# A change to a kernel

A Trainium2 kernel in raw Bass. Each change is traced through the code before it is run; then its result is given, and at the end why.

## The inputs

The reference program's inputs, by name, type and shape:

~~~text
x: float32 [32, 32, 512]
ctx_1024: float32 [32, 257, 512]
mask_BxS2_bf0: bool [32, 257]
L0_xattn_Wq: float32 [512, 1024]
L0_xattn_bq: float32 [1024]
L0_xattn_Wk: float32 [512, 1024]
L0_xattn_bk: float32 [1024]
L0_xattn_Wv: float32 [512, 1024]
L0_xattn_bv: float32 [1024]
L0_xattn_Wo: float32 [1024, 512]
L0_xattn_bo: float32 [512]
L0_attn_w_qkv: float32 [3072, 512]
L0_attn_w_gate: float32 [1024, 512]
L0_attn_w_out: float32 [512, 1024]
L0_ffn_gate_w: float32 [64, 512]
L0_ffn_w_gate: float32 [64, 384, 512]
L0_ffn_w_up: float32 [64, 384, 512]
L0_ffn_w_down: float32 [64, 512, 384]
L1_xattn_Wq: float32 [1024, 512]
L1_xattn_bq: float32 [1024]
L1_xattn_Wk: float32 [1024, 512]
L1_xattn_bk: float32 [1024]
L1_xattn_Wv: float32 [1024, 512]
L1_xattn_bv: float32 [1024]
L1_xattn_Wo: float32 [512, 1024]
L1_xattn_bo: float32 [512]
L1_attn_Wq: float32 [512, 512]
L1_attn_Wk: float32 [512, 512]
L1_attn_Wv: float32 [512, 512]
L1_attn_Wo: float32 [512, 512]
L1_ffn_W_experts: float32 [8, 512, 512]
L1_ffn_b_experts: float32 [8, 512]
L1_ffn_W_router: float32 [8, 512]
L1_ffn_b_router: float32 [8]
~~~

## The kernel

This version passes the check below. Parts that the changes do not touch are left out, as marked.

~~~python
import itertools
from contextlib import ExitStack, contextmanager
import concourse.bass as bass
from concourse import mybir
F32 = mybir.dt.float32
BF16 = mybir.dt.bfloat16
I32 = mybir.dt.int32
U32 = mybir.dt.uint32
U8 = mybir.dt.uint8
ALU = mybir.AluOpType
ACT = mybir.ActivationFunctionType
AX = mybir.AxisListType
P = 128
B, S, D = 32, 32, 512
TILES = B * S // P
SEQS = P // S
KD = D // P
NCTX = 257
TAIL = NCTX - S
H = 16
DH = 64
HD = H * DH
BANK = 512
EXPERTS, TOPK, CAP, INTER = 64, 8, 128, 384
# ... lines 25 to 46 left out
class Count:
# ... lines 48 to 51 left out
    def value(self, back=0):
        n = self.n - back
        return n if self.i is None else self.i * self.per + n
# ... lines 55 to 76 left out
class Attention:
    def __init__(self, name, dh, loads, cross=False, gated=False, rope=False):
        self.name, self.dh, self.loads = name, dh, loads
        self.cross, self.gated, self.rope = cross, gated, rope
        self.width = H * dh
        self.halves = self.width // BANK
# ... lines 83 to 85 left out
        self.by_act = {"xattn0": (), "attn0": ("q", "k", "gate"), "attn1": ("v",)}[name]
# ... lines 87 to 93 left out
def build(nc, t):
    with ExitStack() as ctx:
        def sb(name, words, dt=F32):
            return ctx.enter_context(nc.sbuf_tensor(name, [P, words], dt))[:, :]
        def sem(name):
            return ctx.enter_context(nc.semaphore(name))
# ... lines 100 to 109 left out
        psum = ctx.enter_context(nc.psum_tensor("psum", [P, 8 * BANK], F32))[:, :]
        bank = [psum[:, n * BANK:(n + 1) * BANK] for n in range(8)]
        PROJ, SCORE, TP = 0, 2, 6
        W = KD * HD
        wq0, wk0, wv0, wo0 = carve(arena, 0, W, W, W, W)
# ... lines 115 to 134 left out
        (iota128,) = carve(work, 14080, CAP)
# ... lines 136 to 148 left out
        oT1 = qT1
        (alibi,) = carve(work, 2 * D, H * S)
        (xn2T, router1, brouter, iota8, ebase, blockno, blockrow, tri1, ones1, bexp, eqk) = carve(
            arena, 24576, D, KD * EXPERTS1, EXPERTS1, EXPERTS1, EXPERTS1, BLOCKS1 * EXPERTS1, BLOCKS1, P // 2, P // 2, D,
            TILES * TOPK1 * EXPERTS1)
        (xgk0, xgk1, xgk2, xgk3, xgkT0, xgkT1, yk0, yk1, yk2, wmat) = carve(
            work, 9480, D, D, D, D, D, D, D, D, D, TILES * S)
        (share,) = carve(arena, 0, TILES * TOPK1 * EXPERTS1)
        xgk, xgkT, yk, wT = [xgk0, xgk1, xgk2, xgk3], [xgkT0, xgkT1], [yk0, yk1, yk2], xn[:, 0:TILES * S]
        yg = list(carve(arena, 0, *[D] * (SPARSE * TOPK1)))
        (zeros,) = carve(work, 13900, D)
        tri1, ones1 = tri1.bitcast(BF16), ones1.bitcast(BF16)
        def some(n, at=[0]):
            at[0] += n
            assert at[0] <= 1240, at
            return small[:, at[0] - n:at[0]]
        stats, mv, var, half, root, step = some(6), some(2), some(1), some(1), some(1), some(1)
        mean1, root1 = some(TILES), some(TILES)
        negmax, total, inv, restp = some(H), some(H), some(H), some(H)
        blockmask, causal, rshare = some(S), some(S), some(TILES)
        keymask = some(TILES * S)
        keymask_u8 = some(TILES * S // 4)
        top, rsum, rinv = some(1), some(1), some(1)
        gidx, sidx, wslot = carve(keymask_u8, 2 * H, ROUND, ROUND, ROUND)
        fidx, empty, zero, held = some(1), some(1), some(1), some(1)
        ctok, crow, negc = some(H), some(H), some(SEQS)
        sums, pcol = restp[:, 0:SEQS], some(4)
        w12, slots1 = some(TILES * TOPK1), some(TILES * TOPK1)
        slots1 = slots1.bitcast(U32)
        logit1, prob1, ranked1, chosen1, place1 = (some(EXPERTS1) for _ in range(5))
        selb1, cumb1 = (some(EXPERTS1).bitcast(BF16)[:, 0:EXPERTS1] for _ in range(2))
        both1, place_all, ystart = some(TOPK1 * EXPERTS1), some(TILES * TOPK1), some(EXPERTS1)
        yslots1 = some(TILES * TOPK1).bitcast(U32)
        pair1 = some(TOPK1)
        filled, upto0, upto1 = some(EXPERTS1), some(2 * EXPERTS1), some(2 * EXPERTS1)
        passed, blocke, blocks_ = wmat[:, 0:BLOCKS1 * EXPERTS1], some(BLOCKS1), some(BLOCKS1)
        wfrom, rowfrom = some(BLOCKS1).bitcast(I32), some(BLOCKS1).bitcast(I32)
        xn_d = nc.dram_tensor("xn_rows", (B * S, D), F32, kind="Internal").ap()
        x_d = nc.dram_tensor("x_rows", (B * S, D), F32, kind="Internal").ap()
        xs_d = nc.dram_tensor("expert_rows", (ROWS1, D), F32, kind="Internal").ap()
        y_d = nc.dram_tensor("expert_results", (BLOCKS1 * P, D), F32, kind="Internal").ap()
# ... lines 190 to 196 stand in the diff
                                         "tables1", "experts1")}
        s_ctxh, s_tail_used = sem("ctx_head_loaded"), sem("ctx_tail_summed")
        s_tail = [sem("ctx_tail_even_loaded"), sem("ctx_tail_odd_loaded")]
        s_vrw_d, s_vrw = sem("rest_rows_written"), sem("rest_rows_loaded")
        s_ready = sem("small_tables_ready")
        s_xn = sem("xn_ready")
        s_proj, s_proj_free = sem("projection_full"), sem("projection_taken")
        s_tp, s_tp_free = sem("transposed_full"), sem("transposed_taken")
        s_s, s_sm, s_p = sem("scores_full"), sem("scores_masked"), sem("probs_ready")
        s_gate = sem("gate_ready")
        s_e, s_pt = sem("exponentials_ready"), sem("probs_turned")
        s_o, s_o_ready = sem("output_full"), sem("output_ready")
        s_end = {n: sem("finished_" + n) for n in ("xattn0", "attn0", "moe0", "xattn1", "attn1")}
        s_out = sem("stored")
        s_xn_d, s_x_d, s_x_back = sem("xn_rows_written"), sem("x_rows_written"), [sem("x_tile0_back"), sem("x_back")]
        s_logit, s_exp, s_sel = sem("logits_ready"), sem("routing_exp_ready"), sem("choice_ready")
        s_ew = [sem(f"expert_weights_{j}") for j in range(SLOTS)]
        s_onehot, s_idx, s_slot = sem("onehot_ready"), sem("slots_full"), sem("slots_ready")
        s_gather = [sem("gathered_even"), sem("gathered_odd")]
        s_xgt, s_xgt_free = sem("slots_turned"), sem("slots_turned_taken")
        s_g, s_gu, s_gtanh, s_h = sem("gate_full"), sem("up_full"), sem("expert_tanh_ready"), sem("hidden_ready")
        s_y, s_y_ready = sem("down_full"), sem("down_ready")
        s_scatter = sem("scattered")
        s_onehotT, s_late = sem("late_onehot_ready"), sem("late_rows_full")
        s_ctxT = [sem("ctx_columns_even"), sem("ctx_columns_odd")]
        s_ctxr = [sem("ctx_rows_even"), sem("ctx_rows_odd")]
        s_held = sem("held")
        s_unfilled, s_notes, s_noted_d, s_noted = sem("slots_unfilled"), sem("notes_ready"), sem("notes_written"), sem("notes_loaded")
        s_pcol, s_plast_d, s_plast = sem("last_key_ready"), sem("last_key_probs_written"), [sem("last_key_probs_even"), sem("last_key_probs_odd")]
        s_wmat, s_final = sem("expert_shares_ready"), sem("tile_final")
        s_xr = sem("routed_rows_normalised")
        s_xn2, s_sel1, s_place1 = sem("rows_normalised"), sem("choice1_ready"), sem("places_ready")
        s_zeros, s_cleared, s_scat1 = sem("zeros_ready"), sem("expert_rows_cleared"), sem("expert_rows_scattered")
        s_table, s_whole, s_yplace = sem("block_table_ready"), sem("last_tile_final"), sem("result_places_ready")
        s_xg1 = [sem(f"block_rows_{j}") for j in range(AHEAD)]
        s_y1 = [sem(f"block_results_stored_{j}") for j in range(3)]
        s_bias, s_bias_taken = sem("bias_full"), sem("bias_taken")
        s_yg = [sem(f"results_gathered_{j}") for j in range(SPARSE)]
        xattn0 = Attention("xattn0", DH, {"q": "q0", "k": "k0", "v": "v0", "out": "o0"}, cross=True)
        attn0 = Attention("attn0", DH, {"q": "qkv0", "gate": "gate0", "out": "out0"}, gated=True)
        attn1 = Attention("attn1", D // H, {"q": "aq1", "k": "ak1", "v": "av1", "out": "ao1"}, rope=True)
        weights = {(attn1, "q"): awq1, (attn1, "k"): awk1, (attn1, "v"): awv1, (attn1, "out"): awo1, (xattn0, "q"): wq0, (xattn0, "k"): wk0, (xattn0, "v"): wv0,
                   (xattn0, "out"): wo0, (attn0, "gate"): wgate0, (attn0, "out"): wout0}
        for n, which in enumerate("qkv"):
            weights[attn0, which] = wqkv0[:, n * W:(n + 1) * W]
# ... lines 242 to 260 left out
        def pe_turn_xn(pe, c, parts, banks=2):
# ... lines 262 to 264 left out
            for part in range(parts):
                def emit(to):
                    for j in range(n):
                        at = (part * n + j) * P
# ... lines 269 to 271 left out
        def turn_routed(pe, c, rows=xr):
            c.xr.add()
            wait(pe, s_xr, c.xr.value())
            for part in range(2):
                pe_transpose(pe, c, [rows[:, (part * 2 + j) * P:(part * 2 + j + 1) * P] for j in range(2)])
            return c.tp.value()
        def router_logits(pe, c, turned):
            wait(pe, s_tp_free, turned)
            def emit(to):
                for j in range(KD):
                    done = nc.tensor.matmul(to[:, 0:EXPERTS], xrT[:, j * P:(j + 1) * P],
                                            router0[:, j * EXPERTS:(j + 1) * EXPERTS], start=(j == 0), stop=(j == KD - 1))
                return done
            pe_project(pe, c, emit)
        def slot_positions(pe, c):
            c.sel.add()
            wait(pe, s_sel, c.sel.value())
            def emit(to):
                nc.tensor.matmul(to[:, 0:EXPERTS], tri, selb, start=True, stop=False)
                return nc.tensor.matmul(to[:, 0:EXPERTS], ones, cumb, start=False, stop=True)
            pe_project(pe, c, emit)
        def turn_rows(pe, c, i):
            c.xn2.add()
            wait(pe, s_xn2, c.xn2.value())
            for part in range(2):
                pe_transpose(pe, c, [xn2[:, i * D + (part * 2 + j) * P:i * D + (part * 2 + j + 1) * P] for j in range(2)])
            return c.tp.value()
        def choice_logits(pe, c, turned):
            wait(pe, s_tp_free, turned)
            def emit(to):
                for j in range(KD):
                    done = nc.tensor.matmul(to[:, 0:EXPERTS1], xn2T[:, j * P:(j + 1) * P],
                                            router1[:, j * EXPERTS1:(j + 1) * EXPERTS1], start=(j == 0), stop=(j == KD - 1))
                return done
            pe_project(pe, c, emit)
        def positions_in_experts(pe, c):
            c.sel1.add()
            wait(pe, s_sel1, c.sel1.value())
            def emit(to):
                nc.tensor.matmul(to[:, 0:EXPERTS1], tri1, selb1, start=True, stop=False)
                return nc.tensor.matmul(to[:, 0:EXPERTS1], ones1, cumb1, start=False, stop=True)
            pe_project(pe, c, emit)
        def attention_pe(pe, st, c, following=None, entered=False):
            def turn_xn():
                c.xn.add()
                wait(pe, s_xn, c.xn.value())
                n = KD // st.parts
# ... lines 319 to 325 stand in the diff
                    c.ctxh.add(16)
                    wait(pe, s_ctxh, c.ctxh.value())
                w = weights[st, which].rearrange("p (k n) -> p k n", k=KD)
                for half_ in range(st.halves):
                    def turned(to):
                        for n in range(4):
                            at = half_ * BANK + n * P
                            for j in range(KD):
                                done = nc.tensor.matmul(to[:, n * P:(n + 1) * P], w[:, j, at:at + P],
                                                        src[:, j * P:(j + 1) * P], start=(j == 0), stop=(j == KD - 1))
                        return done
                    def plain(to):
                        for j in range(KD):
# ... lines 339 to 344 stand in the diff
                wait(pe, s_tp_free, c.tp.value())
                project("q", first, st)
                project("k", first, st)
            def turn_rotated(src, taken):
                wait(pe, s_proj_free, taken)
                pe_transpose(pe, c, [src[:, j * P:(j + 1) * P] for j in range(4)])
                return pe, s_tp_free, c.tp.value()
            def rest_keys(taken):
                turn_rotated(q, taken)
                return turn_rotated(k, taken)
            def scores(turned):
                wait(*turned)
                wait(pe, s_o_ready, c.o.value())
                pe.nop(nofuse=True)
                for ch in range(st.chunks):
                    for r in range(st.rows):
                        rows = slice(r * st.dh, (r + 1) * st.dh)
                        for b in range(SEQS):
                            own = slice(ch * P + b * S, ch * P + (b + 1) * S)
                            done = nc.tensor.matmul(bank[SCORE + r][b * S:(b + 1) * S, ch * S:(ch + 1) * S],
                                                    qT[rows, own], kT[rows, own], start=True, stop=True)
                            if ch == st.chunks - 1 and b == SEQS - 1:
                                done.then_inc(s_s, 1)
            def second(first=False, rows=None):
                behind = c.tp.value() if st.gated else c.proj.value()
                for which in st.second:
                    project(which, first)
                    if which == "v" and rows is not None:
                        router_logits(pe, c, rows)
                return pe, s_tp_free if st.gated else s_proj_free, behind
            def values():
                c.pt.add()
                wait(pe, s_pt, c.pt.value())
                pe.nop(nofuse=True)
                for ch in range(st.chunks):
                    for b in range(SEQS):
                        own = slice(b * S, (b + 1) * S)
                        for r in range(st.rows):
                            h, n = ch * st.rows + r, r * st.chunks + ch
                            done = nc.tensor.matmul(bank[SCORE + b][r * st.dh:(r + 1) * st.dh, ch * S:(ch + 1) * S],
                                                    v[own, h * st.dh:(h + 1) * st.dh], pT[own, n * S:(n + 1) * S],
# ... lines 386 to 389 left out
            def project_out(halves=range(2)):
                wait(pe, s_o_ready, c.o.value())
                w = weights[st, "out"].rearrange("p (k n) -> p k n", k=st.chunks)
                for half_ in halves:
                    def emit(to):
                        for j in range(st.chunks):
                            done = nc.tensor.matmul(to[:, 0:D // 2], oT[:, j * P:(j + 1) * P],
                                                    w[:, j, half_ * D // 2:(half_ + 1) * D // 2],
# ... lines 398 to 428 left out
            def tile(rest=False, turn=True, route=None):
# ... lines 430 to 433 left out
                turned = second(rows=None if route is None else turn_routed(pe, c))
# ... lines 435 to 439 left out
                if turn:
                    turn_xn()
                project_out()
                if route is not None:
                    slot_positions(pe, c)
            def rotary():
                turn_xn()
# ... lines 447 to 450 left out
                turn_xn()
                scores(turned)
                pe.wait_ge(s_w[st.loads["out"]], 16)
                for i in range(TILES - 2):
                    queries_keys()
                    taken_q, taken_k = c.proj.value(1), c.proj.value()
                    values()
                    project("v")
                    turn_rotated(q, taken_q)
                    project_out(range(0, 1))
                    turned = turn_rotated(k, taken_k)
                    turn_xn()
                    if i == 1:
                        pe.wait_ge(s_w["tables1"], 16 * TABLES1)
                    if i >= 1:
                        rows = turn_rows(pe, c, i - 1)
                    project_out(range(1, 2))
                    if i >= 2:
                        positions_in_experts(pe, c)
                    scores(turned)
                    if i >= 1:
                        choice_logits(pe, c, rows)
                queries_keys()
                taken = c.proj.value()
                values()
                project("v")
                turned = rest_keys(taken)
                positions_in_experts(pe, c)
                rows = turn_rows(pe, c, TILES - 3)
                scores(turned)
                project_out()
                choice_logits(pe, c, rows)
                values()
                project_out()
                rows = turn_rows(pe, c, TILES - 2)
                positions_in_experts(pe, c)
                choice_logits(pe, c, rows)
                rows = turn_rows(pe, c, TILES - 1)
                positions_in_experts(pe, c)
                return rows
            if st.rope:
                return rotary()
            if not entered:
# ... lines 494 to 501 stand in the diff
                counts += [(c.ctxh, 16)]
            if st.gated:
                tile()
                pe.wait_ge(s_w["tables0"], 16 * TABLES0)
                with rounds(pe, TILES - 3, counts + [(c.xr, 1), (c.sel, 1)]):
                    tile(route=0)
                tile(turn=False, route=0)
                values()
                project_out()
                return
            with rounds(pe, TILES - 3, counts):
                tile()
            tile(rest=True)
            tile()
            queries_keys(True, following)
            values()
            project_out()
        def route_pe(pe, c):
            turned = turn_routed(pe, c)
            router_logits(pe, c, turned)
            turned = turn_routed(pe, c, xr_last)
            slot_positions(pe, c)
            router_logits(pe, c, turned)
            slot_positions(pe, c)
        def experts_pe(pe, c):
            def slots_of(e, r):
                wait(pe, s_onehot, ROUND * r + e + 1)
                wait(pe, s_slot, ROUND * r + e)
                info = slotinfo.rearrange("p (t e n) -> p t e n", t=SOUGHT, e=EXPERTS)
                for j in range(SOUGHT):
                    at = ROUND * r + e
                    if isinstance(at, int):
                        rhs = info[:, j, at, :]
                    else:
                        rhs = slotinfo[:, bass.ds(at * INFO + j * EXPERTS * INFO, INFO)]
                    done = nc.tensor.matmul(bank[7][:, 0:INFO], onehot[e % 2][:, j * CAP:(j + 1) * CAP], rhs,
                                            start=(j == 0), stop=(j == SOUGHT - 1))
                done.then_inc(s_idx, 1)
            def turn(e, r):
                wait(pe, s_gather[e % 2], 64 * r + 16 * (e // 2) + 16)
# ... lines 542 to 587 left out
        def cross_pe(pe, c):
            qpv = qp.rearrange("p (c b n) -> p c b n", c=KD, b=SEQS)
            utv = ut.rearrange("p (c h n) -> p c h n", c=KD, h=H)
            def project_q(behind):
                wait(pe, s_proj_free, c.proj.value(behind))
                w = wq1.rearrange("p (k n) -> p k n", k=KD)
                for half_ in range(2):
                    def emit(to):
                        for j in range(KD):
                            done = nc.tensor.matmul(to, xnT[:, j * P:(j + 1) * P], w[:, j, half_ * BANK:(half_ + 1) * BANK],
# ... lines 598 to 600 left out
            def turn_q(behind=0):
                for half_ in range(2):
                    wait(pe, s_proj_free, c.proj.value(behind + 1 - half_))
                    pe_transpose(pe, c, [q1[:, (half_ * 4 + j) * P:(half_ * 4 + j + 1) * P] for j in range(4)])
# ... lines 605 to 674 left out
            def out_heads(half_):
                w = wv1.rearrange("p (k n) -> p k n", k=KD)
                def emit(to):
                    for pair in range(half_ * 4, half_ * 4 + 4):
# ... lines 679 to 738 left out
        def moe1_pe(pe, c, turned):
# ... lines 740 to 760 left out
            def biases(group):
                pe.wait_ge(s_bias_taken, 4 * group)
                for r in range(4):
                    own = slice(r * S, (r + 1) * S)
# ... lines 765 to 775 left out
            pe.load(registers, wfrom[0:1, :])
# ... lines 777 to 800 left out
        def layernorm(dve, i, to=xn, ready=s_xn, written=lambda: None):
            xt = x[:, bass.ds(i * D, D)]
            dve.drain()
            nc.vector.bn_stats(stats, xt)
            dve.drain()
            nc.vector.bn_aggr(mv, stats)
            dve.drain()
            nc.vector.tensor_scalar(var, mv[:, 1:2], EPS, None, ALU.add)
            dve.drain()
            inverse_root(dve, var, root, step)
            written()
            nc.vector.tensor_scalar(to, xt, mv[:, 0:1], root, ALU.subtract, ALU.mult).then_inc(ready, 1)
# ... lines 813 to 831 left out
        def dve_take_xn(dve, c, parts, banks=2):
            n = D // parts
            for part in range(parts):
                dve_take(dve, c, lambda src: nc.vector.tensor_copy(xnT[:, part * n:(part + 1) * n], src[:, 0:n]), banks)
        def normalise_routed(dve, i):
            layernorm(dve, i, xr, s_xr, lambda: wait(dve, s_xn_d, i * 16))
        def normalise_last(dve):
            layernorm(dve, TILES - 1, xr_last, s_xr)
# ... lines 840 to 898 left out
        def normalise_rows(dve, i):
            layernorm(dve, i, xn2[:, bass.ds(i * D, D)], s_xn2)
# ... lines 901 to 937 left out
        def attention_dve(dve, st, c):
            def take(which, then=lambda: None):
                for half_ in range(st.halves):
                    part = slice(half_ * BANK, (half_ + 1) * BANK)
                    def rotated(src):
                        to, at = {"q": (q, 0), "k": (k, 2 * D)}[which]
                        cos, sin = rope[:, at:at + D], rope[:, at + D:at + 2 * D]
                        swapped = gT[:, 0:D] if which == "q" else gT[:, D:2 * D]
# ... lines 946 to 952 left out
                    def biased(src):
                        to, bias, scale = {"q": (qT, bq0, st.dh ** -0.5), "k": (kT, bk0, 1.0)}[which]
                        return nc.vector.scalar_tensor_tensor(
                            to[:, part].rearrange("p (n c) -> p n c", n=4), src.rearrange("p (n c) -> p n c", n=4), scale,
                            bias[:, 4 * half_:4 * half_ + 4].unsqueeze(2).broadcast_to([P, 4, P]), ALU.mult, ALU.add)
                    def value(src):
                        if st.cross:
                            return nc.vector.tensor_tensor(v[:, part], src, bv0[:, part], ALU.add)
                        return nc.vector.tensor_copy(v[:, part], src)
                    dve_take(dve, c, value if which == "v" else rotated if st.rope else biased)
                    then()
            def first(then=lambda: None):
                for which in "qk":
                    if which not in st.by_act:
                        take(which, then)
# ... lines 968 to 976 left out
            def add_to_x(i, half_):
                part = x[:, bass.ds(i * D + half_ * (D // 2), D // 2)]
                def op(src):
                    if st.gated:
                        return nc.vector.scalar_tensor_tensor(part, src[:, 0:D // 2], 0.5, part, ALU.mult, ALU.add)
                    return nc.vector.tensor_tensor(part, part, src[:, 0:D // 2], ALU.add)
                dve_take(dve, c, op)
                if st.cross:
                    dve.drain()
                    nc.vector.tensor_tensor(part, part, bo0[:, half_ * (D // 2):(half_ + 1) * (D // 2)], ALU.add)
            sv = s.rearrange("p (h n) -> p h n", h=H)
            def shift_scores(i=None):
                if st.cross:
# ... lines 990 to 994 left out
                src = psum[:, SCORE * BANK:(SCORE + st.rows) * BANK].rearrange("p (r n) -> p r n", r=st.rows)[:, :, 0:st.chunks * S]
                mask = alibi.rearrange("p (h n) -> p h n", h=H) if st.rope else (
                    blockmask if st.cross else causal).unsqueeze(1).broadcast_to([P, H, S])
# ... lines 998 to 1003 left out
                if st.cross:
                    nc.vector.tensor_scalar(restp, negmax, MASKED, None, ALU.add).then_inc(s_sm, 1)
            def turn_probs(i=None):
                c.e.add(2 if st.cross else 1)
# ... lines 1008 to 1010 left out
                if st.cross:
# ... lines 1012 to 1016 left out
                if st.cross:
# ... lines 1018 to 1025 left out
            def take_out():
                c.o.add(st.rows)
                wait(dve, s_o, c.o.value())
                src = psum[:, SCORE * BANK:(SCORE + SEQS) * BANK].rearrange("p (b n) -> p b n", b=SEQS)[:, :, 0:st.chunks * S]
# ... lines 1030 to 1044 left out
            def tile(i, ln=True, rest=False, tails=0, route=None):
                if route is not None:
                    normalise_routed(dve, route)
                to_sum = iter(range(tails))
                def sums(takes=iter((1, 2, 1, 2))):
                    for m in itertools.islice(to_sum, next(takes)):
                        sum_tail(m, i * TAILS + 2 + m)
                first(sums if tails else lambda: None)
                if ln:
                    if st.cross and isinstance(i, int) and i + 2 == TILES:
# ... lines 1055 to 1059 left out
                    layernorm(dve, i + 2 if not isinstance(i, int) else (i + 2) % TILES)
# ... lines 1061 to 1065 left out
                if route is not None:
# ... lines 1067 to 1069 left out
                if route is not None:
# ... lines 1071 to 1077 left out
                if route is not None:
                    note_rows(dve, c)
            def rotary():
                dve.wait_ge(s_w["rope"], 16)
                dve.wait_ge(s_w["alibi"], 16)
                first()
# ... lines 1084 to 1087 left out
                def step_(i, places=True, rows=True, ahead=True):
                    shift_scores()
                    if places:
                        take_choice_logits(dve, c)
                    turn_probs()
                    if ahead:
                        layernorm_measured(dve, i + 2)
                    first()
                    if rows:
                        normalise_rows(dve, i - 1)
                    if places:
                        choose_experts(dve, c, i - 2)
                    if not ahead:
                        take_places(dve, c, i - 2)
                        shift_scores()
                    for half_ in range(2):
                        add_to_x(i, half_)
                    if places and ahead:
                        take_places(dve, c, i - 2)
                step_(0, False, False)
                dve.wait_ge(s_w["tables1"], 16 * TABLES1)
                step_(1, False)
                with rounds(dve, TILES - 4, [(c.proj, st.per_proj), (c.s, st.rows), (c.e, 1), (c.route, 1)]) as i:
                    step_(i + 2)
                step_(TILES - 2, ahead=False)
                take_choice_logits(dve, c)
                turn_probs()
                normalise_rows(dve, TILES - 2)
                choose_experts(dve, c, TILES - 3)
                for half_ in range(2):
                    add_to_x(TILES - 1, half_)
                normalise_rows(dve, TILES - 1)
                take_places(dve, c, TILES - 3)
                take_choice_logits(dve, c)
                choose_experts(dve, c, TILES - 2)
                take_places(dve, c, TILES - 2)
            if st.rope:
                rotary()
                return
            if st.cross:
# ... lines 1128 to 1134 stand in the diff
                take("v")
            if st.cross:
                dve.wait_ge(s_const, 16 * 2)
                nc.vector.tensor_scalar(keymask, keymask_u8.bitcast(U8), MASKED, None, ALU.mult)
# ... lines 1139 to 1145 stand in the diff
                    sum_tail(m, m)
            counts = [(c.proj, st.per_proj), (c.s, st.rows), (c.e, 1 + st.cross), (c.o, st.rows)]
            if st.gated:
                counts += [(c.gate, 1)]
            if st.cross:
                counts += [(n, 16 * TAILS // 2) for n in c.tail]
            if st.gated:
                dve.wait_ge(s_unfilled, 16)
                nc.vector.memset(cumb, 0.0)
                tile(0)
                dve.wait_ge(s_w["tables0"], 16 * TABLES0)
                tile(1, route=0)
                with rounds(dve, TILES - 4, counts + [(c.route, 1)]) as i:
                    tile(i + 2, route=i + 1)
                tile(TILES - 2, ln=False, route=TILES - 3)
                take_out()
                normalise_routed(dve, TILES - 2)
                for half_ in range(2):
                    add_to_x(TILES - 1, half_)
                dve.drain()
                nc.vector.tensor_copy(step, step).then_inc(s_end["attn0"], 1)
                normalise_last(dve)
                return
            with rounds(dve, TILES - 3, counts) as i:
                tile(i, tails=TAILS)
            tile(TILES - 3, rest=True)
            tile(TILES - 2)
            take_out()
            for half_ in range(2):
                add_to_x(TILES - 1, half_)
            dve.drain()
            nc.vector.tensor_copy(step, step).then_inc(s_end[st.name], 1)
        def route_dve(dve, c):
            for i in (TILES - 2, TILES - 1):
                take_router_logits(dve, c)
                choose_slots(dve, c)
                note_slots(dve, c, i)
            dve.drain()
        def experts_dve(dve, c):
            posv = posm.rearrange("p (t e) -> p t e", t=SOUGHT)
            def ask(e, r):
# ... lines 1187 to 1192 left out
                nc.vector.tensor_tensor(onehot[e % 2].rearrange("p (t n) -> p t n", t=SOUGHT),
                                        iota128.unsqueeze(1).broadcast_to([P, SOUGHT, CAP]),
                                        place.broadcast_to([P, SOUGHT, CAP]), ALU.is_equal).then_inc(s_onehot, 1)
            def answer(e, r, late=False):
# ... lines 1197 to 1209 left out
                if late:
                    nc.vector.scalar_tensor_tensor(fidx, fidx, float(NOWHERE), empty, ALU.add, ALU.add)
                    dve.drain()
                    nc.vector.tensor_scalar(onehotT[n % LATE], iota128, fidx, None, ALU.is_equal).then_inc(s_onehotT, 1)
# ... lines 1214 to 1231 left out
            dve.wait_ge(s_w["iota128"], 16)
# ... lines 1233 to 1250 left out
        def cross_dve(dve, c):
            qpv = qp.rearrange("p (c b h n) -> p c b h n", c=KD, b=SEQS, h=H)
            utv = ut.rearrange("p (c h b n) -> p c h b n", c=KD, h=H, b=SEQS)
            def take_q():
                for half_ in range(2):
                    part = slice(half_ * BANK, (half_ + 1) * BANK)
                    dve_take(dve, c, lambda src: nc.vector.scalar_tensor_tensor(
                        q1[:, part], src, DH ** -0.5, bq1[:, part], ALU.mult, ALU.add))
# ... lines 1259 to 1281 left out
            def normalise():
# ... lines 1283 to 1289 left out
                for rt in range(4):
                    part = p1[:, rt * NCTX:rt * NCTX + 2 * P]
                    nc.vector.tensor_scalar(part, part, inv[:, rt:rt + 1], None, ALU.mult).then_inc(s_p, 1)
# ... lines 1293 to 1317 left out
            def take_heads(half_):
                part = slice(half_ * BANK, (half_ + 1) * BANK)
                dve_take(dve, c, lambda src: nc.vector.tensor_tensor(
                    oT1[:, part].rearrange("p (n c) -> p n c", n=4), src.rearrange("p (n c) -> p n c", n=4),
                    bv1[:, 4 * half_:4 * half_ + 4].unsqueeze(2).broadcast_to([P, 4, P]), ALU.add))
# ... lines 1323 to 1328 left out
            def tile(i, final):
# ... lines 1330 to 1348 left out
                if not final:
                    normalise()
                    layernorm(dve, (i + 2) % TILES)
# ... lines 1352 to 1355 left out
            layernorm(dve, 0)
# ... lines 1357 to 1367 left out
            layernorm(dve, 1)
# ... lines 1369 to 1474 left out
        def act_take(act, c, to, tanh=False, scale=None):
# ... lines 1476 to 1480 left out
            elif scale is not None:
# ... lines 1482 to 1485 left out
        def take_routed(act, c, i, rows=xr):
# ... lines 1487 to 1490 left out
            for part in range(2):
                act_take(act, c, xrT[:, part * 2 * P:(part + 1) * 2 * P])
# ... lines 1493 to 1495 left out
        def attention_act(act, st, c, entered=False):
            def take_xn():
                n = D // st.parts
                for part in range(st.parts):
                    act_take(act, c, xnT[:, part * n:(part + 1) * n])
            def take_first():
                if st.gated:
                    for to, scale in ((qT, st.dh ** -0.5), (kT, None)):
                        for half_ in range(st.halves):
                            act_take(act, c, to[:, half_ * BANK:(half_ + 1) * BANK], scale=scale)
            def take_second():
                if st.gated:
                    wait(act, s_o_ready, c.o.value())
                    for half_ in range(st.halves):
                        act_take(act, c, gT[:, half_ * BANK:(half_ + 1) * BANK], tanh=True)
# ... lines 1511 to 1513 left out
            def take_rows():
                for part in range(2):
                    act_take(act, c, xn2T[:, part * 2 * P:(part + 1) * 2 * P])
# ... lines 1517 to 1520 left out
            def exps():
                c.sm.add(2 if st.cross else 1)
                wait(act, s_sm, c.sm.value())
                nc.scalar.activation(s, s, ACT.Exp).then_inc(s_e, 1)
                if st.cross:
                    nc.scalar.activation(restp, restp, ACT.Exp).then_inc(s_e, 1)
            def rotary():
                own = [a.rearrange("p b (k n) -> p b k n", n=S) for a in (
                    psum[:, SCORE * BANK:(SCORE + SEQS) * BANK].rearrange("p (b n) -> p b n", b=SEQS)[:, :, 0:st.chunks * S],)][0]
# ... lines 1530 to 1533 left out
                def step_(places=True, rows=True, ahead=True):
# ... lines 1535 to 1540 left out
                    if ahead:
# ... lines 1542 to 1544 left out
                c.vals.add(TILES * (xattn0.rows + attn0.rows))
# ... lines 1546 to 1553 left out
                step_(ahead=False)
# ... lines 1555 to 1584 left out
            with rounds(act, TILES - 1, [(c.tp, st.per_tp), (c.sm, 1 + st.cross), (c.o, 1)]):
# ... lines 1586 to 1612 left out
        def cross_act(act, c):
            qpv = qp.rearrange("p (c b h n) -> p c b h n", c=KD, b=SEQS, h=H)
            def turned(to):
                for half_ in range(2):
                    act_take(act, c, to[:, half_ * BANK:(half_ + 1) * BANK])
# ... lines 1618 to 1654 left out
        def moe1_act(act, c):
            def take_block(k):
                act_take(act, c, xgkT[k % 2])
            for part in range(2):
                act_take(act, c, xn2T[:, part * 2 * P:(part + 1) * 2 * P])
# ... lines 1660 to 1670 left out
        def _(pe):
            c = Counts()
            pe.wait_ge(s_ident, 16)
            attention_pe(pe, xattn0, c, following=attn0)
# ... lines 1675 to 1681 left out
        def _(dve):
            c = Counts()
            dve.wait_ge(s_x0, 16)
            layernorm(dve, 0)
            attention_dve(dve, xattn0, c)
# ... lines 1687 to 1693 left out
        def _(act):
            c = Counts()
            attention_act(act, xattn0, c)
# ... lines 1697 to 1739 left out
            hold()
            pool.dma_start(noted, noted_d.rearrange("(p e) n -> p (e n)", p=CAP)).then_inc(s_noted, 16)
            pool.wait_ge(s_xn_d, 16 * TILES)
            gather(0, 0)
            gather(1, 0)
            gather(2, 0)
            pool.wait_ge(s_x_d, 16 * TILES)
            eight(0, False)
            with rounds(pool, EXPERTS // ROUND - 2, [(holds, 2 * ROUND)]) as r:
                eight(r + 1, False)
            eight(EXPERTS // ROUND - 1, True)
            pool.wait_ge(s_scatter, 16 * EXPERTS)
            nc.gpsimd.memset(zeros, 0.0).then_inc(s_zeros, 1)
            pool.wait_ge(s_cleared, 16 * TILES)
            for i in range(SPARSE):
                pool.wait_ge(s_place1, i + 1)
                hold()
                for r in range(TOPK1):
                    n = i * TOPK1 + r
                    pool.indirect_dma_start(xs_d, bass.IndirectOffsetOnAxis(ap=slots1[:, n:n + 1], axis=0),
                                            xn2[:, i * D:(i + 1) * D], None).then_inc(s_scat1, 16)
            for j in range(len(yk)):
                pool.wait_ge(s_y1[j], 16 * len(range(j, BLOCKS1, len(yk))))
            pool.wait_ge(s_yplace, 1)
            hold()
            for i in range(SPARSE):
                for r in range(TOPK1):
                    n = i * TOPK1 + r
                    pool.indirect_dma_start(yg[n], None, y_d, bass.IndirectOffsetOnAxis(
                        ap=yslots1[:, n:n + 1], axis=0)).then_inc(s_yg[i], 16)
        @block.sync
        def _(sp):
            def load(to, name, k, s_):
                sp.dma_start(to.rearrange("p (k n) -> p k n", k=k),
                             t[name].rearrange("(k p) n -> p k n", p=P)).then_inc(s_, 16)
            def load_row(to, name, s_):
                sp.dma_start(to, t[name].partition_broadcast(P)).then_inc(s_, 16)
            def load_head(i):
                sp.dma_start(ctxh, t["ctx_head"][bass.ds(i * P, P), :]).then_inc(s_ctxh, 16)
            def load_tail(m, n):
# ... lines 1780 to 1786 stand in the diff
            load(wk0, "k0", KD, s_w["k0"])
            load(wv0, "v0", KD, s_w["v0"])
            for to, name in ((bv0, "bv0"), (bo0, "bo0")):
                load_row(to, name, s_w["bias_vo0"])
# ... lines 1791 to 1798 stand in the diff
            def load_next_head(i, projected):
                sp.wait_ge(s_proj, projected)
                load_head(i)
            def load_tails(i):
                for m in range(TAILS):
                    sp.wait_ge(s_tail_used, i * TAILS + m + 1)
                    load_tail(m, i * TAILS + m + 2)
            load_next_head(1, xattn0.first_proj)
            load_tails(0)
            with sp.Fori(1, TILES - 3) as i:
                load_next_head(i + 1, i * xattn0.per_proj + 4)
                load_tails(i)
            load_next_head(TILES - 2, (TILES - 3) * xattn0.per_proj + 4)
            load(wqkv0, "qkv0", 3 * KD, s_w["qkv0"])
            load_next_head(TILES - 1, (TILES - 2) * xattn0.per_proj + 5)
            sp.wait_ge(s_proj_free, (TILES - 2) * xattn0.per_proj + 7)
            for g in range(4):
                sp.dma_start(vrw_d[:, g * P:(g + 1) * P], vrw_part[g * B:(g + 1) * B, :]).then_inc(s_vrw_d, 16)
            sp.wait_ge(s_vrw_d, 16 * 4)
            for b in range(SEQS):
                sp.dma_start(vrw[b * S:(b + 1) * S, :].rearrange("p (t d) -> p t d", t=TILES),
                             vrw_d[b::SEQS, :].unsqueeze(0).broadcast_to([S, TILES, D])).then_inc(s_vrw, 16)
            sp.wait_ge(s_proj, (TILES - 1) * xattn0.per_proj + 5)
            load(wgate0, "gate0", KD, s_w["gate0"])
            load(wout0, "out0", HD // P, s_w["out0"])
            sp.wait_ge(s_end["xattn0"], 1)
            load(router0, "router0", KD, s_w["tables0"])
            for to, name in ((tokens, "tokens"), (tri, "tri"), (ones, "ones"), (iota64, "iota64"), (tokenrow, "tokenrow")):
                sp.dma_start(to, t[name]).then_inc(s_w["tables0"], 16)
            sp.dma_start(iota128, t["iota128"]).then_inc(s_w["iota128"], 16)
            for j in range(SLOTS):
                if j == 2:
                    sp.wait_ge(s_end["attn0"], 1)
                sp.dma_start(slots[j], t["experts0"][j * P:(j + 1) * P, :]).then_inc(s_ew[j], 16)
            with sp.Fori(1, EXPERTS // SLOTS) as r:
                for j in range(SLOTS):
                    sp.wait_ge(s_y, r * 4 - 3 + j)
                    sp.dma_start(slots[j], t["experts0"][bass.ds((r * SLOTS + j) * P, P), :]).then_inc(s_ew[j], 16)
            sp.wait_ge(s_onehot, EXPERTS)
            load(wq1, "q1", KD, s_w["q1"])
            load(wk1, "k1", HD // P, s_w["k1"])
            load(wv1, "v1", KD, s_w["v1"])
# ... lines 1841 to 1853 left out
            before = TILES * (xattn0.per_proj + attn0.per_proj) + 3 + CROSS_PROJ
            mixed = [KD, 2 * KD, 3 * KD, 4 * KD + 3]
            taken0 = before + (TILES - 1) * CROSS_TILE + SEQS * KD + 3 + TILES * attn1.per_proj + FIRST1
            turned0 = TILES * (xattn0.per_tp + attn0.per_tp + CROSS_TP + attn1.per_tp)
            before_s = TILES * (xattn0.rows + attn0.rows)
# ... lines 1859 to 1875 left out
            load(wo1, "o1", HD // P, s_w["o1"])
# ... lines 1877 to 1891 left out
            load(awq1, "aq1", KD, s_w["aq1"])
            load(awk1, "ak1", KD, s_w["ak1"])
            load(awv1, "av1", KD, s_w["av1"])
# ... lines 1895 to 1900 left out
            load(awo1, "ao1", KD, s_w["ao1"])
            load(router1, "router1", KD, s_w["tables1"])
# ... lines 1903 to 1915 left out
            sp.load(registers, rowfrom[0:1, :])
# ... lines 1917 to 1935 left out
def kernel(**inputs):
# ... lines 1937 to 1948 left out
    arrays = {
# ... lines 1950 to 1954 left out
        "q0": a["L0_xattn_Wq"], "k0": a["L0_xattn_Wk"], "v0": a["L0_xattn_Wv"], "o0": a["L0_xattn_Wo"],
        "bq0": a["L0_xattn_bq"].reshape(HD // P, P).T, "bk0": a["L0_xattn_bk"].reshape(HD // P, P).T,
        "bv0": a["L0_xattn_bv"], "bv0_group": np.repeat(a["L0_xattn_bv"].reshape(4, HD // 4), B, axis=0), "bo0": a["L0_xattn_bo"],
        "qkv0": qkv, "gate0": transposed(a["L0_attn_w_gate"]), "out0": transposed(a["L0_attn_w_out"]),
# ... lines 1959 to 1973 left out
    arrays.update({
        "experts0": np.concatenate([by_partition(transposed(a["L0_ffn_" + n])) for n in ("w_gate", "w_up", "w_down")], axis=1),
        "router0": transposed(a["L0_ffn_gate_w"]),
        "iota128": np.tile(np.arange(CAP, dtype=np.float32), (P, 1)),
# ... lines 1978 to 2007 left out
~~~

## The check

Each version is built for the chip and then run in the instruction-level simulator with its race detector on. The run must end, and the outputs must be finite and agree with the reference within bounds. A version can fail by a data race, a semaphore race, a deadlock, NaN or inf, wrong values, a read of memory that it has not written, or a refusal by the build. The simulator fills memory that was never written with NaN and refuses most reads of bytes that still belong to an earlier tile.

## Change 1, to the kernel above

~~~diff
--- before.py
+++ after.py
@@ -190,7 +190,7 @@
         plast_d = nc.dram_tensor("last_key_probs", (B, H * S), F32, kind="Internal").ap()
         noted_d = nc.dram_tensor("noted_slots", (CAP * EXPERTS, 3), F32, kind="Internal").ap()
         vrw_d = nc.dram_tensor("rest_rows", (B, D), F32, kind="Internal").ap()
-        s_x0, s_x = sem("x_tile0_loaded"), sem("x_loaded")
+        s_x0, s_x1, s_x = sem("x_tile0_loaded"), sem("x_tile1_loaded"), sem("x_loaded")
         s_ident, s_const = sem("identity_loaded"), sem("constants_loaded")
         s_w = {n: sem("loaded_" + n) for n in ("q0", "k0", "v0", "o0", "bias_qk0", "bias_vo0", "qkv0", "gate0", "out0", "tables0", "iota128",
                                          "k1", "v1", "q1", "o1", "ctx_last", "bias_q1", "bias1", "bo1", "rope", "alibi", "aq1", "ak1", "av1", "ao1",
@@ -319,7 +319,8 @@
                 for part in range(st.parts):
                     pe_transpose(pe, c, [xn[:, (part * n + j) * P:(part * n + j + 1) * P] for j in range(n)])
             def project(which, first=False, st=st):
-                if first and which in st.loads:
+                halved = st is xattn0 and which == "q"
+                if first and which in st.loads and not halved:
                     pe.wait_ge(s_w[st.loads[which]], 16)
                 src = ctxh if st.cross and which in "kv" else xnT
                 if st.cross and which == "k":
@@ -339,6 +340,8 @@
                             done = nc.tensor.matmul(to, src[:, j * P:(j + 1) * P], w[:, j, half_ * BANK:(half_ + 1) * BANK],
                                                     start=(j == 0), stop=(j == KD - 1))
                         return done
+                    if first and halved:
+                        pe.wait_ge(s_w["q0"], 16 * (half_ + 1))
                     emit = turned if which in st.turned else plain
                     (pe_project_act if which in st.by_act else pe_project)(pe, c, emit)
             def queries_keys(first=False, st=st):
@@ -494,8 +497,11 @@
                 turn_xn()
                 queries_keys(True)
             turned = second(True)
+            if st.cross:
+                turn_xn()
             scores(turned)
-            turn_xn()
+            if not st.cross:
+                turn_xn()
             pe.wait_ge(s_w[st.loads["out"]], 16)
             counts = [(c.xn, 1), (c.proj, st.per_proj), (c.tp, st.per_tp), (c.pt, 1), (c.o, 1)]
             if st.cross:
@@ -1128,7 +1134,12 @@
                 dve.wait_ge(s_w["bias_qk0"], 16 * 2)
                 nc.vector.tensor_scalar(bq0, bq0, DH ** -0.5, None, ALU.mult)
                 dve.drain()
-            first()
+            ahead = iter((1,) if st.cross else ())
+            def second_rows():
+                for i in ahead:
+                    dve.wait_ge(s_x1, 16)
+                    layernorm(dve, i)
+            first(second_rows)
             if st.cross:
                 dve.wait_ge(s_w["bias_vo0"], 16 * 3)
             if "v" not in st.by_act:
@@ -1139,7 +1150,7 @@
                 dve.wait_ge(s_x, 16)
             if st.gated:
                 correct(1)
-            layernorm(dve, 1)
+                layernorm(dve, 1)
             softmax(0)
             if st.cross:
                 for m in range(2):
@@ -1780,7 +1791,11 @@
                 sp.dma_start(tail[m % 2], t["ctx_tail"][bass.ds(n * P, P), :]).then_inc(s_tail[m % 2], 16)
             sp.dma_start(x[:, 0:D], t["x"][0:P, :]).then_inc(s_x0, 16)
             sp.dma_start(ident, t["ident"]).then_inc(s_ident, 16)
-            load(wq0, "q0", KD, s_w["q0"])
+            for half_ in range(2):
+                part = slice(half_ * BANK, (half_ + 1) * BANK)
+                sp.dma_start(wq0.rearrange("p (k n) -> p k n", k=KD)[:, :, part],
+                             t["q0"].rearrange("(k p) n -> p k n", p=P)[:, :, part]).then_inc(s_w["q0"], 16)
+            sp.dma_start(x[:, D:2 * D], t["x"][P:2 * P, :]).then_inc(s_x1, 16)
             sp.dma_start(bq0, t["bq0"]).then_inc(s_w["bias_qk0"], 16)
             sp.dma_start(bk0, t["bk0"]).then_inc(s_w["bias_qk0"], 16)
             load_head(0)
@@ -1791,8 +1806,8 @@
             sp.dma_start(bv0_group, t["bv0_group"]).then_inc(s_w["bias_vo0"], 16)
             sp.dma_start(causal, t["mask_causal"]).then_inc(s_const, 16)
             sp.dma_start(keymask_u8.bitcast(U8), t["mask"]).then_inc(s_const, 16)
-            sp.dma_start(x[:, D:].rearrange("p (t d) -> p t d", t=TILES - 1),
-                         t["x"][P:, :].rearrange("(t p) d -> p t d", p=P)).then_inc(s_x, 16)
+            sp.dma_start(x[:, 2 * D:].rearrange("p (t d) -> p t d", t=TILES - 2),
+                         t["x"][2 * P:, :].rearrange("(t p) d -> p t d", p=P)).then_inc(s_x, 16)
             load(wo0, "o0", H * DH // P, s_w["o0"])
             load_tail(0, 0)
             load_tail(1, 1)
~~~

### Trace

1. The hunks, in order.
 - Semaphores: `s_x1` is added, named "x_tile1_loaded".
 - `project`: xattn0's "q" skips the single wait on `s_w["q0"]`. Before each half it runs `pe.wait_ge(s_w["q0"], 16 * (half_ + 1))`.
 - PE entry: for the cross stage `turn_xn()` moves ahead of `scores(turned)`. It touches xn, TP banks 6 and 7, `s_xn` and `s_tp`.
 - DVE entry: `layernorm(dve, 1)` for the cross stage moves into `first(second_rows)`, behind a wait on `s_x1`. The gated stage keeps its own call.
 - SP: the wq0 load becomes two DMAs of 512 columns per k block, both on `s_w["q0"]`.
 - SP: x tile 1 is loaded by its own DMA on `s_x1`.
 - SP: the `s_x` DMA now covers tiles 2 to 7 only.

2. New weight access patterns. wq0 holds `W = KD * HD` = 4096 words, seen as [128, 4, 1024]. Half 0 writes columns 0 to 511 of each k block and half 1 writes columns 512 to 1023. The DRAM side is `(k p) n -> p k n` with the same column slice, so both sides are [128, 4, 512]. Partition is dim 0 and the last dim is contiguous. The halves are disjoint and together cover all 4096 words. They are legal DMAs and every word gets written.

3. Which half does PE read after which wait? In `turned`, `at = half_ * BANK + n * P` gives columns 0, 128, 256, 384 for half 0 and 512 to 896 for half 1. In `plain` the slice is `half_ * BANK:(half_ + 1) * BANK`. Half 0 therefore needs only the first DMA, and the wait is at 16. Half 1 needs the second, and the wait is at 32. The waits sit before the `pe_project` call that runs `emit`, so the placement is right.

4. Can the value 16 be reached without the first DMA being complete? SP issues:
 - half 0: `sp.dma_start(...)...then_inc(s_w["q0"], 16)`
 - half 1: the same line, with no `wait_ge` between them.
 The loop body holds only the slice and the DMA, so both transfers are in flight on one semaphore. The outer non-unit dim is 128 on both sides, so k = 16. Each transfer posts sixteen separate +1 increments, one from each DMA engine. Under "DMA: Bandwidth & Descriptors", the Trainium skill states that with two DMAs in flight on one semaphore a wait for the first one's count can pass before the first has landed, because the second's early completions fill the count. It also says completion is not FIFO per issuing engine.

5. An example with numbers: engines 0 to 14 finish their share of half 0, giving 15. Engine 0 then finishes its share of half 1, giving 16. `pe.wait_ge(s_w["q0"], 16)` passes while engine 15's share of half 0 is still unwritten. By the skill's swizzle, engine 15 writes partitions 92 to 95 and 124 to 127. The matmul contracts over all 128 partitions, so it would read bytes not yet written. The wait at 16 can be met by different increments.

6. Does something else order half 0 before the first matmul? PE has waited on `s_ident`, on `s_xn` and on the transposed copies. `s_ident` comes from an earlier DMA in the SP queue and `s_xn` depends on `s_x0`. Neither depends on the wq0 transfers. The old single wait on `s_w["q0"]` is skipped by `not halved`. Nothing printed closes this. The wait at 32 for half 1 is sound, since 32 is the total of all increments.

7. Do the other multi-DMA semaphores in the printed code show the same pattern? `bias_qk0` is waited at `16 * 2` and `s_vrw_d` at `16 * 4`, both totals. `s_tail` is split into even and odd semaphores. `load_next_head` waits on `s_proj` before the next head DMA goes out on `s_ctxh`, so those loads are separated by consumption. The new `s_w["q0"]` wait is a partial count over concurrent DMAs and differs from all of these.

8. Coverage of x. The DMAs write `x[:, 0:D]`, `x[:, D:2 * D]` and `x[:, 2 * D:]` of 6 tiles, from DRAM rows 0-127, 128-255 and 256-1023. `t=TILES - 2` is 6, matching (1024 - 256) / 128. Tile 1 is read first by `layernorm(dve, i)` with i = 1, after `dve.wait_ge(s_x1, 16)`. The semaphore has one DMA and one count. The `s_x` wait remains in the DVE entry before the steady loop, whose first layernorm is tile 2.

9. Does the early layernorm overwrite xn while PE still transposes tile 0? `first` takes "q" half 0, then calls `then()`. That take waits for a projection, which PE issues after all the tile-0 transposes. The skill says matmuls complete in program order, so the reads of xn are done. The iterator `ahead` gives 1 once; later `then()` calls find it empty. For attn0 it is empty from the start, and the `layernorm(dve, 1)` under `if st.gated` covers that stage. `s_xn` gets one increment per tile as before.

10. Does PE's earlier `turn_xn()` deadlock? It needs the second `s_xn`, which DVE gives after the first q half, before it needs anything from `scores`. PE's remaining projections need DVE to go on taking banks, and after `s_x1` it does. SP issues the tile-1 load with no wait in front. The transposes use banks 6 and 7, disjoint from the score banks. The entry order on ACT and the value of `st.parts` are in left-out lines, so exact bank reuse is not established there. The old tile-0 xnT is read only by q, because k and v use `ctxh`, and q precedes the new transposes on PE.

11. Does `halved` leak into the next stage? `queries_keys(True, following)` passes attn0 as `st`, so `st is xattn0` is false and the wait on `qkv0` stays. Later xattn0 tiles have `first=False` and wait on nothing for weights, which is sound after the wait at 32.

12. Weighing. The x split and the reordering show no printed fault. The two halves of wq0 share `s_w["q0"]` without a separating wait, and PE waits for 16 of 32, at the very first projection. Any schedule with both DMAs outstanding has this ambiguous wait. The same fault could be seen as a data race on wq0, but the object first at issue is the semaphore count. The forecast is a semaphore race reported at `pe.wait_ge(s_w["q0"], 16)`.

Verdict before the run: it fails with a semaphore race (chance of passing: 14 in 100).

### Result

The version failed with a semaphore race.

~~~text
SemaphoreRace: PE (I-60) waits for semaphore $105 loaded_q0 >= 16, which can be met by SP (I-11033) (incremented it to 16) and also by SP (I-11034) (incremented it to 32): on hardware the wait may pass after either.
~~~

## Trying a fix

Steps 4 and 5 found this fault: SP (I-11033) and SP (I-11034) are the two wq0 halves, and PE (I-60) waits for 16 on their shared semaphore $105 loaded_q0. Each half needs its own semaphore; ordering the DMAs instead would serialise the split load.

~~~diff
--- before.py
+++ after.py
@@ -193,5 +193,5 @@
         s_x0, s_x1, s_x = sem("x_tile0_loaded"), sem("x_tile1_loaded"), sem("x_loaded")
         s_ident, s_const = sem("identity_loaded"), sem("constants_loaded")
-        s_w = {n: sem("loaded_" + n) for n in ("q0", "k0", "v0", "o0", "bias_qk0", "bias_vo0", "qkv0", "gate0", "out0", "tables0", "iota128",
+        s_w = {n: sem("loaded_" + n) for n in ("q0", "q0_right", "k0", "v0", "o0", "bias_qk0", "bias_vo0", "qkv0", "gate0", "out0", "tables0", "iota128",
                                          "k1", "v1", "q1", "o1", "ctx_last", "bias_q1", "bias1", "bo1", "rope", "alibi", "aq1", "ak1", "av1", "ao1",
                                          "tables1", "experts1")}
@@ -342,5 +342,5 @@
                         return done
                     if first and halved:
-                        pe.wait_ge(s_w["q0"], 16 * (half_ + 1))
+                        pe.wait_ge(s_w[("q0", "q0_right")[half_]], 16)
                     emit = turned if which in st.turned else plain
                     (pe_project_act if which in st.by_act else pe_project)(pe, c, emit)
@@ -1795,5 +1795,5 @@
                 part = slice(half_ * BANK, (half_ + 1) * BANK)
                 sp.dma_start(wq0.rearrange("p (k n) -> p k n", k=KD)[:, :, part],
-                             t["q0"].rearrange("(k p) n -> p k n", p=P)[:, :, part]).then_inc(s_w["q0"], 16)
+                             t["q0"].rearrange("(k p) n -> p k n", p=P)[:, :, part]).then_inc(s_w[("q0", "q0_right")[half_]], 16)
             sp.dma_start(x[:, D:2 * D], t["x"][P:2 * P, :]).then_inc(s_x1, 16)
             sp.dma_start(bq0, t["bq0"]).then_inc(s_w["bias_qk0"], 16)
~~~

Each wq0 half now has one DMA, one semaphore and a wait for its full 16, so neither wait can be met by the other transfer. PE still waits for both halves before the q projection ends. One more semaphore is taken, and the total in use is not printed. The moved `turn_xn()` and layernorm were not reached by the first run's verdict, and their partners on ACT are left out, but the counts keep their order. Passing is likely. Chance of passing: 86 in 100.

The patched version failed with a data race.

~~~text
RaceCondition: Single-core race (core 0)
READ(small) without proper synchronization with prior op WRITE(small) which is DVE instruction #30, but this READ is only synchronized with DVE instructions through #27.
Prior Instruction I-6474 : DVE TensorScalarPtr wait:S[constants_loaded]>=32 out=[dt.float32@small_set+164:[[1240, 128], [1, 256]]] in=[dt.uint8@small_set+1680:[[4960, 128], [1, 256]], -1000000000000000000000000000000] op0=AluOpType.mult reverse0=False op1=AluOpType.bypass reverse1=False apply_transpose=False is_tensor_scalar_addr=False is_scalar_tensor_tensor=False is_tensor_tensor_scan=False negate_second_output=False 
Current Instruction I-6476 : DVE TensorTensor wait:S[x_loaded]>=16 out=[dt.float32@small_set+92:[[1240, 128], [1, 32]]] in=[dt.float32@small_set+124:[[1240, 128], [1, 32]], dt.float32@small_set+164:[[1240, 128], [1, 32]]] op=AluOpType.min 
~~~

### A second try, on top of the first

The semaphore race on loaded_q0 is gone, and a second fault that it hid now shows. DVE I-6474 writes `keymask` from `keymask_u8` after `constants_loaded` >= 32. I-6476, after `x_loaded` >= 16, takes the minimum of `small` words 124 and 164 on into word 92. Counting `some(...)`, these are `causal`, `keymask` and `blockmask`. The read is ordered only through DVE instruction 27, not 30. It likely opens `softmax(0)`, whose body is left out. In the original, `layernorm(dve, 1)` stood between and its `dve.drain()` calls ordered them; change 1 moved that call under `if st.gated:`. A repair must supply a drain for the cross stage between write and reader. Directly behind the write it serves any later DVE reader, and the early layernorm stays.

~~~diff
--- before.py
+++ after.py
@@ -1148,4 +1148,5 @@
                 dve.wait_ge(s_const, 16 * 2)
                 nc.vector.tensor_scalar(keymask, keymask_u8.bitcast(U8), MASKED, None, ALU.mult)
+                dve.drain()
                 dve.wait_ge(s_x, 16)
             if st.gated:
~~~

The drain completes the write of `keymask`, and every earlier DVE write, before `blockmask` is formed. No DVE compute instruction of the printed entry then stands between it and `softmax(0)`, so the ordering lost with the layernorm is restored. It adds no count, space or cross-engine wait, so no deadlock comes from it. What remains is the ACT order around the earlier `turn_xn()`, which is left out, and a third fault not yet reached. A pass is likely. Chance of passing: 88 in 100.

The patched version passed the check.

The last run confirms both repairs together under the check; the patched version was not run on a chip. The separate semaphores cure the loaded_q0 fault and keep the split load, and the drain restores the lost order on the cross path without undoing the early layernorm. The second try's "must supply a drain" is too strict: an increment on the write of `keymask`, with a DVE wait for it before the read, would order them too. No printed line shows another place to mend. The drain's reader was placed in `softmax(0)` by a guess at left-out lines, marked likely, and the patch does not depend on it.

## Why change 1 failed

The deciding rule is in the message and in the Trainium skill's "DMA: Bandwidth & Descriptors": two DMAs in flight on one semaphore can fill each other's count, so a wait below their combined total does not show that the first has landed. The original kernel had one `load(wq0, "q0", KD, s_w["q0"])` and one wait at 16, its full total. A chip would be exposed too: that page reports stale partitions on trn2 from this sharing. This kernel was not run on one.

The second fault has its own rule, in the skill's "VectorE: DVE Perf Modes": program order on one engine does not make a read after a write safe. The write has to be ordered before the read, here by a drain. Before the change, the drains inside `layernorm(dve, 1)` gave that order.

The trace in hindsight. The forecast was right about the failure. Steps 4 and 5 decided it, and step 6 rightly found nothing else that orders half 0. Steps 9 and 12 missed one effect of the move: `layernorm(dve, 1)` had put its drains between the write of `keymask` and `softmax(0)`, and change 1 took them away on the cross path. The first try had only the semaphores mended and failed with that data race, so change 1 held two faults and the first hid the second. The trace named no separate second fault. The possible data race on wq0 in step 12 is the same fault as the semaphore race, and the patched version removes it. The pass found no fault in the bank and xn reuse of steps 9 and 10, but their account still rests partly on left-out bodies such as the projection and take helpers.

To carry over. When one DMA load is split into pieces so that a consumer can start early, check whether the pieces share a semaphore while both are in flight. A wait below their combined total does not show that the first piece has landed. When a call is moved, check also which drains inside it ordered the instructions around its old place.
